# A change to a kernel

A Trainium2 kernel in raw Bass. Each change is traced through the code before it is run; then its result is given, and at the end why.

## The inputs

The reference program's inputs, by name, type and shape:

~~~text
L0_attn_query: float32 [32, 256, 128]
L0_attn_W_qkv: float32 [384, 128]
L0_attn_b_qkv: float32 [384]
L0_attn_W_out: float32 [128, 128]
L0_attn_b_out: float32 [128]
L0_attn_quantum_weights: float32 [4, 8, 8]
L0_attn_photonic_phases: float32 [16, 128]
L0_attn_entanglement_gates: float32 [3, 8, 4]
L0_attn_superposition_logits: float32 [4]
L0_ffn_w_gate: int32 [384, 128]
L0_ffn_w_up: int32 [384, 128]
L0_ffn_w_down: int32 [128, 384]
L1_attn_Wq: float32 [128, 128]
L1_attn_Wk: float32 [128, 128]
L1_attn_Wv: float32 [128, 128]
L1_attn_Wo: float32 [128, 128]
L1_ffn_Wg: float32 [8, 128]
L1_ffn_W1: float32 [8, 128, 512]
L1_ffn_b1: float32 [8, 512]
L1_ffn_W2: float32 [8, 512, 128]
L1_ffn_b2: float32 [8, 128]
~~~

## The kernel

This version passes the check below. Parts that the changes do not touch are left out, as marked.

~~~python
from contextlib import ExitStack
import concourse.bass as bass
from concourse import mybir
F32 = mybir.dt.float32
BF16 = mybir.dt.bfloat16
U32 = mybir.dt.uint32
I32 = mybir.dt.int32
ALU = mybir.AluOpType
ACT = mybir.ActivationFunctionType
AX = mybir.AxisListType.X
P = 128
T = 2
E = 128
NH, HD = 8, 16
NC = 4
DEPTH = 3
GW = (NH - 1) * HD
HID = 384
NCH = HID // P
H1N, DK = 16, 8
NPAIR = H1N // 2
NX, CAP, FF = 8, 64, 512
NF = FF // P
GRP = 8
EPS = 1e-5
SIGN = 0x80000000
MASKED = -1e30
TWO_PI = 6.283185307179586
PI_HALF = TWO_PI / 4
TURN_HI = 6.28125
TURN_LO = TWO_PI - TURN_HI
ROUND = 12582912.0
ARENA = 28768
DVE_A_STEPS = 35
DVE_B_STEPS = 34
POOL_ORDER = "A1B1A2B1A4B3A10B1"
ACT_ORDER = "A1B1A1B3A2B3A1B9A1B2A1B1A1B3A1B2A1B2"
PE_ORDER = "A1B1A1B35A3B1A1B1A1B1A1B2A3B2A1"
DVE_ORDER = "A3B3A1B1A3B9A1B1A4B1A4B1A8B14A25B2A1B5A2B5A1"
def build(nc, A, out):
    x_in = A["L0_attn_query"]
    B = x_in.shape[0]
    ROWS = min(P, B * NX)
    HALVES = B * NX // ROWS
    NG = B // GRP
    assert B % GRP == 0 and ROWS * HALVES == B * NX
    ctx = ExitStack()
    with ctx:
        def sb(name, shape, dt=F32):
            return ctx.enter_context(nc.sbuf_tensor(name, shape, dt))
        def psum(name, shape, dt=F32):
            return ctx.enter_context(nc.psum_tensor(name, shape, dt))
        sems = {}
        def S(name):
            if name not in sems:
                sems[name] = ctx.enter_context(nc.semaphore(name))
            return sems[name]
        arena = sb("arena", [P, ARENA])
        def carver():
            at = [0]
            def carve(name, shape, dt=F32):
                n = 1
                for s in shape[1:]:
                    n *= s
                words = n if dt != BF16 else n // 2
                a = arena[0:shape[0], at[0]:at[0] + words]
                at[0] += words
                assert at[0] <= ARENA, (name, at[0])
                if dt != F32:
                    a = a.bitcast(dt)
                names = "abcde"[:len(shape) - 1]
                return a if len(shape) == 2 else a.rearrange(
                    f"p ({' '.join(names)}) -> p {' '.join(names)}", **dict(zip(names, shape[1:])))
            return carve
        first, third = carver(), carver()
        x3_d = nc.dram_tensor("x3_scratch", (B, T * P, E), F32, kind="Internal").ap()
        xn4_d = nc.dram_tensor("xn4_scratch", (B, T * P, E), F32, kind="Internal").ap()
# ... lines 78 to 85 left out
        w1 = sb("w1", [P, NX, FF])
        w2 = sb("w2", [P, NX, NF, E])
        b1 = sb("b1", [P, NX, NF])
        b2_row = sb("b2_row", [1, NX, E])
        row = sb("row", [1, 632])
        rows = sb("rows", [P, 632])
        ones_row = sb("ones_row", [1, P])
        ident = sb("ident", [P, P])
        ident_b = sb("ident_b", [P, P], BF16)
        mask_qk = sb("mask_qk", [P, 2, P], BF16)
        mask_kq = sb("mask_kq", [P, 2, P], BF16)
        pick_head = sb("pick_head", [P, H1N, P], BF16)
        slot_ids = sb("slot_ids", [P, CAP])
        neg_half = sb("neg_half", [P, 48])
        spare = sb("spare", [P, 4])
        tiny = sb("tiny", [P, 1])
# ... lines 102 to 164 left out
        HG, VW = H1N // 2, 8 * DK + 8
# ... lines 166 to 180 left out
        gate_p_all = sb("gate_p_all", [P, T, B * NX])
        prod = first("prod", [P, T, 3, 1024])
        NWP = 3
        wprod = first("wprod", [P, NWP, 1024])
        p_exp = first("p_exp", [P, 2, 2, 384])
        slots = sb("slots", [P, T, B * NX])
        xn_pair = [third(f"xn_pair_{i}", [P, 2, T, E]) for i in range(2)]
        x3_pair = [third(f"x3_pair_{i}", [P, 2, T, E]) for i in range(2)]
        y_out = [third(f"y_out_{i}", [P, 2, T, E]) for i in range(2)]
        onehot_0 = third("onehot", [P, 2 * T * NX * CAP])
        weighted_0 = third("weighted", [P, T * NX * 2 * CAP])
        x_sel = third("x_sel", [P, NX, GRP, CAP])
        h_flat = third("h_act", [P, 2 * NF * GRP * CAP])
        h_act = h_flat.rearrange("p (a f n) -> p a f n", a=2, f=NF)
        HALF = 2 * T * NX * CAP
        onehot = [a.rearrange("p (b t n) -> p b t n", b=2, t=T) for a in (onehot_0, h_flat[:, 0:HALF])]
        weighted = [a.rearrange("p (t e n) -> p t e n", t=T, e=NX) for a in (weighted_0, h_flat[:, HALF:2 * HALF])]
        y_exp = third("y_exp", [P, NX, GRP // 2, E])
        spread_flat = third("spread", [P, GRP // 2 * T * NX * P])
        spread = spread_flat.rearrange("p (m t e n) -> p m t e n", m=GRP // 2, t=T, e=NX)
        start = carver()
        raw = start("raw", [P, 384])
        raw_out = start("raw_out", [P, 128])
# ... lines 204 to 215 left out
        choice = carver()
        g_rows = choice("g_rows", [P, HALVES, 256])
        g_left = choice("g_left", [P, HALVES, 256])
        g_mask = choice("g_mask", [P, HALVES, 256])
        g_rank = choice("g_rank", [P, HALVES, 256])
        g_one = choice("g_one", [P, 256])
        g_top = choice("g_top", [P, HALVES, 8])
        pa = psum("pa", [P, T, 512])
        pb = psum("pb", [P, 512])
        pc = psum("pc", [P, 512])
        pd = psum("pd", [P, 4, 512])
        pd_b = pd[:, :, :].bitcast(BF16)
        pc_b = pc[:, :].bitcast(BF16)
        def chain(sem, steps):
            n = [0]
            def link(eng, b, ins):
                n[0] += 1
                k = n[0]
                ins.then_inc(S(sem), 1)
                yield
                eng.wait_ge(S(sem), b * steps + k)
            return link, n
        def setup_sync(sp):
            def load(dst, src, name="w_in"):
                sp.dma_start(dst, src, allow_slow_non_contiguous=True).then_inc(S(name), 16)
            flat = lambda a, n: A[n].rearrange(a)
            load(row[:, 0:16], flat("a b -> (a b)", "L0_attn_photonic_phases")[0:15 * 129 + 1:129].rearrange("(o n) -> o n", o=1), "row_in")
# ... lines 243 to 257 left out
        W_IN = 10 * 16
        def setup_scalar_dma(act):
            act.dma_start(w1[:, :, :], A["L1_ffn_W1"].rearrange("e h f -> h e f")).then_inc(S("experts_in"), 16)
            act.dma_start(w2[:, :, :, :], A["L1_ffn_W2"].rearrange("e (c p) h -> p e c h", p=P)).then_inc(S("experts_in"), 16)
            with nc.allow_non_contiguous_dma("4096 single words, once"):
                act.dma_start(b1[:, :, :], A["L1_ffn_b1"].rearrange("e (c p) -> p e c", p=P)).then_inc(S("experts_in"), 16)
            act.dma_start(b2_row[:, :, :], A["L1_ffn_b2"].rearrange("(o e) h -> o e h", o=1)).then_inc(S("experts_in"), 16)
        EXPERTS_IN = 4 * 16
        def setup_gpsimd(g):
            def step(ins):
                ins.then_inc(S("pool_setup"), 1)
            step(g.memset(ident[:, :], 0.0))
            step(g.memset(ident_b[:, :], 0.0))
            step(g.memset(mask_qk[:, :, :], 0.0))
            step(g.memset(mask_kq[:, :, :], 0.0))
            step(g.memset(pick_head[:, :, :], 1.0))
            step(g.memset(neg_half[:, :], -0.5))
            step(g.memset(stack[:, :, :, :, :], 0.0))
            step(g.iota(slot_ids[:, :], [[1, CAP]], base=0, channel_multiplier=0, allow_small_or_imprecise_dtypes=True))
            g.wait_ge(S("pool_setup"), 8)
            for m in (ident, ident_b):
                step(g.affine_select(out=m[:, :], in_=m[:, :], compare_op=ALU.not_equal, fill=1.0, base=0,
                                     pattern=[[-1, P]], channel_multiplier=1))
            step(g.affine_select(out=mask_qk[:, :, :], in_=mask_qk[:, :, :], compare_op=ALU.is_ge, fill=MASKED, base=0,
                                 pattern=[[0, 2], [-1, P]], channel_multiplier=1))
            step(g.affine_select(out=mask_kq[:, :, :], in_=mask_kq[:, :, :], compare_op=ALU.is_ge, fill=MASKED, base=0,
                                 pattern=[[0, 2], [1, P]], channel_multiplier=-1))
            step(g.affine_select(out=pick_head[:, :, :], in_=pick_head[:, :, :], compare_op=ALU.is_ge, fill=0.0, base=0,
                                 pattern=[[-3, H1N], [0, P]], channel_multiplier=1))
            g.wait_ge(S("pool_setup"), 13)
            step(g.affine_select(out=pick_head[:, :, :], in_=pick_head[:, :, :], compare_op=ALU.is_ge, fill=0.0, base=2,
                                 pattern=[[3, H1N], [0, P]], channel_multiplier=-1))
            g.wait_ge(S("pool_setup"), 14)
        POOL_SETUP = 14
        def setup_vector(v):
            n = [0]
            def link(ins):
                n[0] += 1
                ins.then_inc(S("dve_setup"), 1)
                v.wait_ge(S("dve_setup"), n[0])
            link(v.memset(ones_row[:, :], 1.0))
# ... lines 299 to 341 left out
            link(v.tensor_reduce(tmp[:, 40:41], sl_v, AX, ALU.max))
            v.tensor_scalar(tmp[:, 44:48], sl_v, tmp[:, 40:41], None, ALU.subtract).then_inc(S("sup_off"), 1)
            v.wait_ge(S("sup_exp"), 1)
            link(v.tensor_reduce(tmp[:, 52:53], tmp[:, 48:52], AX, ALU.add))
# ... lines 346 to 351 left out
            link(v.tensor_scalar(scaled_up, raw_up.bitcast(I32), 1.0 / 127.0, None, ALU.mult))
            v.tensor_scalar(scaled_down, raw_down.bitcast(I32), 0.5 / 127.0, None, ALU.mult).then_inc(S("w_scaled"), 1)
            v.wait_ge(S("w_turned"), 1)
            link(v.tensor_copy(w_qkv_t[:, :], pd[:, 0, 0:384]))
# ... lines 356 to 362 left out
        def setup_scalar(act):
            act.wait_ge(S("angles"), 1)
            act.activation(sines, ang, ACT.Sin).then_inc(S("sines"), 1)
            act.wait_ge(S("sup_off"), 1)
            act.activation(tmp[:, 48:52], tmp[:, 44:48], ACT.Exp).then_inc(S("sup_exp"), 1)
            act.wait_ge(S("setup_done"), 1)
        def setup_tensor(pe):
            pe.wait_ge(S("row_in"), 6 * 16)
            pe.wait_ge(S("dve_setup"), 1)
            pe.matmul(pa[:, 0, 0:504], ones_row[:, :], row[:, 0:504], start=True, stop=True)
            pe.matmul(pa[:, 1, 0:128], ones_row[:, :], row[:, 504:632], start=True, stop=True).then_inc(S("rows_ps"), 1)
            pe.wait_ge(S("pool_setup"), POOL_SETUP)
            pe.wait_ge(S("w_scaled"), 1)
            for c in range(3):
                cs = slice(c * 128, c * 128 + 128)
                pe.transpose(pd[:, 0, cs], raw[:, cs], ident[:, :])
                pe.transpose(pd[:, 1, cs], scaled[:, cs], ident[:, :])
                pe.transpose(pd[:, 2, cs], scaled_up[:, cs], ident[:, :])
                pe.transpose(pd[:, 3, cs], scaled_down[:, cs], ident[:, :])
            pe.transpose(pb[:, 0:128], wout_s, ident[:, :])
            pe.transpose(pc[:, 0:NX], raw_route, ident[0:NX, 0:NX]).then_inc(S("w_turned"), 1)
            pe.wait_ge(S("setup_done"), 1)
        heads = lambda a, n=NH: a.rearrange("p (i d) -> p i d", d=HD)
        def norm_apply(v, src, mv, rstd, dst, done):
            for t in range(T):
                v.tensor_scalar(dst[:, t, :], src[:, t, :], mv[:, t, 0:1], rstd[:, t:t + 1],
                                ALU.subtract, ALU.mult).then_inc(S(done), 1)
        link_a, count_a = chain("dve_a", DVE_A_STEPS)
        link_b, count_b = chain("dve_b", DVE_B_STEPS)
        def vector_a(v, b):
            count_a[0] = 0
            L = lambda ins: link_a(v, b, ins)
# ... lines 395 to 406 left out
            v.wait_ge(S("dve_a"), b * DVE_A_STEPS + 4)
            v.tensor_scalar(var_a[:, :], mv_a[:, :, 1], EPS, None, ALU.add).then_inc(S("a_var"), 1)
            yield
            v.wait_ge(S("a_rstd"), b + 1)
# ... lines 411 to 417 left out
            yield from L(v.tensor_reduce(ssq[:, :], qkv_sq[:, :].rearrange("p (g d) -> p g d", d=HD), AX, ALU.add))
            v.tensor_scalar(ssq[:, :], ssq[:, :], 1e-24, None, ALU.max).then_inc(S("a_ssq"), 1)
            yield
            v.wait_ge(S("a_rnorm"), 2 * b + 1)
            rn = rnorm[:, :].rearrange("p (t g) -> p t g", t=T)
            q4 = qkv[:, :, :].rearrange("p t (g d) -> p t g d", d=HD)
            v.tensor_tensor(state[:, 0, :, :, :].rearrange("p t k (i d) -> p t (k i) d", d=HD), q4[:, :, 0:16, :],
                            rn[:, :, 0:16].unsqueeze(3).broadcast_to([P, T, 16, HD]), ALU.mult).then_inc(S("a_state"), 1)
            st = state[:, :, :, :, :].rearrange("p c t k n -> p c (t k) n")
            st8 = state[:, :, :, :, :].rearrange("p c t k n -> p (c t k) n")
# ... lines 428 to 512 left out
        def prod4(t, k):
            return prod[:, t, k, :].rearrange("p (i j d) -> p i j d", i=NH, d=HD)
        def over_j(a):
            return heads(a).unsqueeze(2).broadcast_to([P, NH, NH, HD])
        def over_i(a):
            return heads(a).unsqueeze(1).broadcast_to([P, NH, NH, HD])
        def vector_clip(v, b, t):
            v.wait_ge(S("a_mag"), 2 * b + t + 1)
            yield from link_a(v, b, v.tensor_scalar(mag[:, t, :], mag[:, t, :], 1e-6, 1.0, ALU.max, ALU.min))
            v.scalar_tensor_tensor(clipped[:, t, :].bitcast(U32), pa[:, t, :].bitcast(U32), SIGN,
                                   mag[:, t, :].bitcast(U32), ALU.bitwise_and, ALU.bitwise_or).then_inc(S("a_clip"), 1)
# ... lines 524 to 635 left out
        def vector_b(v, b):
            count_b[0] = 0
            L = lambda ins: link_b(v, b, ins)
# ... lines 639 to 707 left out
        def part(p, k):
            return p[:, k, :, :].rearrange("p t (h d) -> p (t h) d", d=DK)
        def put(k, first, n, step, p):
            return (stack[:, k, :, first:first + (n - 1) * step + 1:step, :],
                    part(p, k).unsqueeze(2).broadcast_to([P, T * H1N, n, DK]))
        def gpsimd_norm(g, b, n):
            g.wait_ge(S("b_var"), 3 * b + n + 1)
            g.tensor_tensor(rstd_b[:, :], var_b[:, :], neg_half[:, 0:2], ALU.pow).then_inc(S("b_rstd"), 1)
# ... lines 716 to 731 left out
        def scalar_xnt(act, b, n):
            act.wait_ge(S("b_xnt"), 3 * b + n + 1)
            act.activation(xnt_b[:, :], pc[:, 0:256], ACT.Copy).then_inc(S("b_xnts"), 1)
        def scalar_b(act, b):
# ... lines 736 to 771 left out
            act.activation(max_t[:, 0:256], pc_b[:, 768:1024], ACT.Copy)
            act.activation(max_t[:, 256:384], pc_b[:, 896:1024], ACT.Copy).then_inc(S("b_mts"), 1)
            for h in range(NPAIR):
                s = h % 2
# ... lines 776 to 781 left out
            act.wait_ge(S("b_pv"), 8 * b + 8)
            act.activation(o_raw[0:VW, :], pc[0:VW, :], ACT.Copy).then_inc(S("b_oraw"), 1)
            yield
            act.wait_ge(S("b_ot"), b + 1)
            act.activation(o_t[:, :], pd[:, 0, 0:256], ACT.Copy).then_inc(S("b_ots"), 1)
            yield
            scalar_xnt(act, b, 2)
# ... lines 789 to 792 left out
        def tensor_xnt(pe, b, n):
            pe.wait_ge(S("b_xn"), 6 * b + 2 * n + 2)
            pe.transpose(pc[:, 0:128], xn_b[:, 0, :], ident[:, :])
            pe.transpose(pc[:, 128:256], xn_b[:, 1, :], ident[:, :]).then_inc(S("b_xnt"), 1)
            yield
            pe.wait_ge(S("b_xnts"), 3 * b + n + 1)
        def tensor_b(pe, b):
# ... lines 800 to 831 left out
            def qk(k, h, t0, n=1):
                lo = 64 * (h % 2)
                return stack_t[lo:lo + 48, k, h // 2, t0 * P:(t0 + n) * P]
# ... lines 835 to 837 left out
            def on_diagonal(o):
                return o.rearrange("p (a n) -> p a n", n=P)[:, 0:3:2, :]
# ... lines 840 to 854 left out
            def scores(h2):
                if h2 >= 2:
                    pe.wait_ge(S("b_e"), 8 * b + h2 - 1)
                for h in (2 * h2, 2 * h2 + 1):
                    o = pd[:, 2 * (h2 % 2) + h % 2, :]
                    pe.matmul(on_diagonal(o), ident_b[:, :], mask_kq[:, :, :], start=True, stop=False, skip_group_check=True)
                    pe.matmul(o[:, 0:384], pick_head[:, h, :], max_t[:, :], start=False, stop=False, skip_group_check=True)
                    pe.matmul(o[:, 0:256], qk(1, h, 0), qk(0, h, 0, 2), start=False, stop=True, skip_group_check=True)
                    mm = pe.matmul(o[:, 256:384], qk(1, h, 1), qk(0, h, 1), start=False, stop=True, skip_group_check=True)
                mm.then_inc(S("b_s2"), 1)
            def values(h2):
                pe.wait_ge(S("b_e"), 8 * b + h2 + 1)
                for h in (2 * h2, 2 * h2 + 1):
                    p = p_exp[:, h2 % 2, h % 2, :]
                    g, j = divmod(h, HG)
                    v_of = lambda t: v_pad[:, 2 * t + g, j * VW:j * VW + VW]
                    o = pc[0:VW, g * 256:g * 256 + 256]
                    pe.matmul(o, v_of(0), p[:, 0:256], start=(j == 0), stop=False, skip_group_check=True)
                    mm = pe.matmul(o[:, 128:256], v_of(1), p[:, 256:384], start=False, stop=(j == HG - 1), skip_group_check=True)
                mm.then_inc(S("b_pv"), 1)
# ... lines 875 to 892 left out
            pe.transpose(pd[:, 0, 0:128], o_n[:, 0, :], ident[:, :])
            pe.transpose(pd[:, 0, 128:256], o_n[:, 1, :], ident[:, :]).then_inc(S("b_ot"), 1)
            yield
            pe.wait_ge(S("b_ots"), b + 1)
# ... lines 897 to 907 left out
        def sync_a(sp, b):
            sp.wait_ge(S("x_taken"), b)
            sp.dma_start(x_land[:, :, :], tiles(x_in[b])).then_inc(S("x_in"), 16)
        def sync_b(sp, b):
            sp.wait_ge(S("x3_ready"), b + 1)
            sp.dma_start(tiles(x3_d[b]), x3[:, :, :]).then_inc(S("x3_gone"), 16)
            sp.wait_ge(S("b_xn"), 6 * b + 6)
            sp.dma_start(tiles(xn4_d[b]), xn_b[:, :, :]).then_inc(S("xn4_gone"), 16)
        def vector_choose(v):
            n = [0]
            def link(ins):
                n[0] += 1
                ins.then_inc(S("dve_choose"), 1)
                v.wait_ge(S("dve_choose"), n[0])
            v.wait_ge(S("rows_turned"), 1)
            R = ROWS
            for h in range(HALVES):
                link(v.tensor_copy(g_rows[0:R, h, :], pd[0:R, h, 0:256]))
            link(v.memset(g_one, 1.0))
            src = g_rows
            for k in range(CAP // 8):
                for h in range(HALVES):
                    v.max(g_top[0:R, h, :], src[0:R, h, :]).then_inc(S("dve_choose"), 1)
                    n[0] += 1
                v.wait_ge(S("dve_choose"), n[0])
                for h in range(HALVES):
                    v.match_replace(g_left[0:R, h, :], g_top[0:R, h, :], src[0:R, h, :], -1.0).then_inc(S("dve_choose"), 1)
                    n[0] += 1
                v.wait_ge(S("dve_choose"), n[0])
                src = g_left
            for h in range(HALVES):
                link(v.tensor_scalar(g_mask[0:R, h, :], g_left[0:R, h, :], 0.0, None, ALU.is_lt))
                link(v.tensor_tensor_scan(g_rank[0:R, h, :], g_one[0:R, :], g_mask[0:R, h, :], 0.0, ALU.mult, ALU.add))
                link(v.tensor_tensor(g_rank[0:R, h, :], g_rank[0:R, h, :], g_mask[0:R, h, :], ALU.mult))
                link(v.tensor_scalar(g_rank[0:R, h, :], g_rank[0:R, h, :], -1.0, None, ALU.add))
            v.tensor_copy(g_top[0:R, 0, 0:1], g_one[0:R, 0:1]).then_inc(S("ranks"), 1)
            v.wait_ge(S("slots_turned"), 1)
            for t in range(T):
                for h in range(HALVES):
                    link(v.tensor_copy(slots[:, t, h * R:h * R + R], pd[:, 2 + t, h * 128:h * 128 + R]))
            v.tensor_copy(spare[:, 3:4], g_one[:, 0:1]).then_inc(S("chosen"), 1)
            v.wait_ge(S("chosen"), 1)
        def tensor_choose(pe):
            pe.wait_ge(S("b_gate"), B)
            R = ROWS
            for h in range(HALVES):
                for t in range(T):
                    mm = pe.transpose(pd[0:R, h, t * P:t * P + P], gate_p_all[:, t, h * R:h * R + R], ident[:, :])
            mm.then_inc(S("rows_turned"), 1)
            pe.wait_ge(S("ranks"), 1)
            for t in range(T):
                for h in range(HALVES):
                    mm = pe.transpose(pd[:, 2 + t, h * 128:h * 128 + R], g_rank[0:R, h, t * P:t * P + P], ident[0:R, 0:R])
            mm.then_inc(S("slots_turned"), 1)
        NM = GRP // 2
        PAIRS_FREE = {"c_sel": 3, "c_turned": 5, "c_added": 2, "out_gone_0": 1, "out_gone_1": 1}
        def load_xn(sp, g, m):
            sp.wait_ge(S("c_sel"), 2 * (g * NM + m) + 1)
            sp.dma_start(xn_pair[m % 2].rearrange("p b t e -> p (b t) e"), pairs(xn4_d, g, m)).then_inc(S(f"c_xn_in_{m % 2}"), 16)
        def load_x3(sp, g, m):
            sp.wait_ge(S("c_added"), g * NM + m + 1)
            sp.dma_start(x3_pair[m % 2].rearrange("p b t e -> p (b t) e"), pairs(x3_d, g, m)).then_inc(S(f"c_x3_in_{m % 2}"), 16)
        def store_out(sp, g, m):
            sp.wait_ge(S("c_added"), g * NM + m + 3)
            sp.dma_start(pairs(out, g, m), y_out[m % 2].rearrange("p b t e -> p (b t) e")).then_inc(S(f"out_gone_{m % 2}"), 16)
        def sync_experts(sp, g, last):
            for m in range(2, NM):
                load_xn(sp, g, m)
            load_x3(sp, g, 0)
            load_x3(sp, g, 1)
            if not last:
                load_xn(sp, g + 1, 0)
                load_xn(sp, g + 1, 1)
            for m in range(NM):
                store_out(sp, g, m)
                if m + 2 < NM:
                    load_x3(sp, g, m + 2)
        def pairs(d, g, m):
            flat = d.rearrange("b (t p) e -> p (b t) e", p=P)
            return flat[:, bass.ds(g * (GRP * T) + m * 2 * T, 2 * T), :]
        def oh(a, b):
            return a[:, b, :, :].rearrange("p t (e s) -> p t e s", s=CAP)
        def gate_columns(g, m, b):
            return bass.ds(g * (GRP * NX) + (2 * m + b) * NX, NX)
        def vector_experts(v, g):
            def make_onehot(m):
                v.wait_ge(S("c_sel"), 2 * NM * g + 2 * m + 1)
                for b in range(2):
                    where = slots[:, :, gate_columns(g, m, b)].unsqueeze(3).broadcast_to([P, T, NX, CAP])
                    v.tensor_tensor(oh(onehot[m % 2], b), slot_ids[:, :].unsqueeze(1).unsqueeze(1).broadcast_to([P, T, NX, CAP]),
                                    where, ALU.is_equal).then_inc(S("c_onehot"), 1)
            def keep_spread(m):
                for k in range(4):
                    v.wait_ge(S("c_turned"), 4 * NM * g + 4 * m + k + 6)
                    v.tensor_copy(spread_flat[:, m * 2048 + k * 512:m * 2048 + k * 512 + 512], pd[:, k, :]).then_inc(S("c_spread"), 1)
            make_onehot(0)
            for m in range(NM):
                if m + 1 < NM:
                    make_onehot(m + 1)
                keep_spread(m)
            for e in range(NX):
                v.wait_ge(S("c_y"), NX * g + e + 1)
                v.tensor_copy(y_exp[:, e, :, :].rearrange("p m n -> p (m n)"), pa[:, e % 2, :]).then_inc(S("c_yexp"), 1)
            for m in range(NM):
                v.wait_ge(S(f"c_x3_in_{m % 2}"), 16 * (NM // 2 * g + m // 2) + 16)
                v.wait_ge(S("c_scattered"), NM * g + m + 1)
                v.wait_ge(S(f"out_gone_{m % 2}"), 16 * (NM // 2 * g + m // 2) + 1)
                for b, bank in enumerate(banks(m)):
                    y = v.tensor_tensor(y_out[m % 2][:, b, :, :].rearrange("p t e -> p (t e)"),
                                        x3_pair[m % 2][:, b, :, :].rearrange("p t e -> p (t e)"), bank[:, 0:256], ALU.add)
                y.then_inc(S("c_added"), 1)
        def banks(m):
            return (pc, pb) if m % 2 == 0 else (pd[:, 0, :], pd[:, 1, :])
        def gpsimd_experts(gp, g):
            for m in range(NM):
                gp.wait_ge(S("c_turned"), 4 * NM * g + 4 * m + 1)
                for b in range(2):
                    weight = gate_p_all[:, :, gate_columns(g, m, b)].unsqueeze(3).broadcast_to([P, T, NX, CAP])
                    gp.wait_ge(S("c_onehot"), 2 * NM * g + 2 * m + b + 1)
                    gp.tensor_tensor(weighted[m % 2][:, :, :, b * CAP:b * CAP + CAP], oh(onehot[m % 2], b), weight,
                                     ALU.mult).then_inc(S("c_weighted"), 1)
        def scalar_experts(act, g):
            for m in range(NM):
                for b in range(2):
                    act.wait_ge(S("c_sel"), GRP * g + 2 * m + b + 4)
                    act.activation(x_sel[:, :, 2 * m + b, :], pa[:, b, :].rearrange("p (e s) -> p e s", s=CAP),
                                   ACT.Copy).then_inc(S("c_xsel"), 1)
            for e in range(NX):
                for f in range(NF):
                    act.wait_ge(S("c_h"), NX * NF * g + NF * e + f + 1)
                    if f == 0 and e >= 2:
                        act.wait_ge(S("c_y"), NX * g + e - 1)
                    act.activation(h_act[:, e % 2, f, :], pd[:, f, :], ACT.Gelu_apprx_tanh, bias=b1[:, e, f:f + 1])\
                        .then_inc(S("c_gelu"), 1)
        def tensor_experts(pe, g):
            for m in range(NM):
                pe.wait_ge(S(f"c_xn_in_{m % 2}"), 16 * (NM // 2 * g + m // 2) + 16)
                pe.wait_ge(S("c_onehot"), 2 * NM * g + 2 * m + 2)
                for b in range(2):
                    if m:
                        pe.wait_ge(S("c_xsel"), GRP * g + 2 * m + b - 1)
                    for t in range(T):
                        mm = pe.matmul(pa[:, b, :], xn_pair[m % 2][:, b, t, :], onehot[m % 2][:, b, t, :],
                                       start=(t == 0), stop=(t == T - 1))
                    mm.then_inc(S("c_sel"), 1)
                pe.wait_ge(S("c_weighted"), 2 * NM * g + 2 * m + 2)
                if m:
                    pe.wait_ge(S("c_spread"), 4 * NM * g + 4 * m)
                else:
                    pe.wait_ge(S("c_added"), NM * g + 2)
                for k in range(4):
                    for j in range(4):
                        t, e = divmod(4 * k + j, NX)
                        mm = pe.transpose(pd[:, k, j * P:j * P + P], weighted[m % 2][:, t, e, :], ident[:, :])
                    mm.then_inc(S("c_turned"), 1)
            pe.wait_ge(S("c_xsel"), GRP * g + GRP)
            pe.wait_ge(S("c_spread"), 4 * NM * g + 4 * NM)
            def up(e):
                for f in range(NF):
                    if e:
                        pe.wait_ge(S("c_gelu"), NX * NF * g + NF * (e - 1) + f + 1)
                    pe.matmul(pd[:, f, :], w1[:, e, f * P:f * P + P], x_sel[:, e, :, :].rearrange("p b s -> p (b s)"),
                              start=True, stop=True).then_inc(S("c_h"), 1)
            def down(e):
                pe.wait_ge(S("c_gelu"), NX * NF * g + NF * e + NF)
                if e >= 2:
                    pe.wait_ge(S("c_yexp"), NX * g + e - 1)
                for m in range(NM):
                    o = pa[:, e % 2, m * E:m * E + E]
                    pe.matmul(o, ones_row[:, :], b2_row[:, e, :], start=True, stop=False)
                    for f in range(NF):
                        mm = pe.matmul(o, h_act[:, e % 2, f, m * P:m * P + P], w2[:, e, f, :], start=False, stop=(f == NF - 1))
                mm.then_inc(S("c_y"), 1)
            for e in range(NX + 1):
                if e < NX:
                    up(e)
                if e:
                    down(e - 1)
            pe.wait_ge(S("c_yexp"), NX * g + NX)
            for m in range(NM):
                pe.wait_ge(S("c_added"), NM * g + m + 1)
                for t in range(T):
                    for e in range(NX):
                        for b, bank in enumerate(banks(m)):
                            lo = b * CAP
                            mm = pe.matmul(bank[:, t * E:t * E + E], spread[lo:lo + CAP, m, t, e, :],
                                           y_exp[lo:lo + CAP, e, m, :], start=(e == 0), stop=(e == NX - 1))
                mm.then_inc(S("c_scattered"), 1)
        def pieces_of(order):
            runs = order.replace("A", " A").replace("B", " B").split()
            return "".join(r[0] * int(r[1:]) for r in runs)
        def both(stage_a, stage_b, eng, b, order):
            run = {"A": stage_a(eng, b), "B": stage_b(eng, b - 1)}
            for s in pieces_of(order):
                next(run[s])
            assert all(next(r, None) is None for r in run.values())
        def alone(stage, eng, b):
            for _ in stage(eng, b):
                pass
        def sequences(stage_a, stage_b, eng, order):
            alone(stage_a, eng, 0)
            with eng.Fori(1, B) as b:
                both(stage_a, stage_b, eng, b, order)
            alone(stage_b, eng, B - 1)
        block = ctx.enter_context(nc.Block())
        @block.sync
        def _(sp):
            setup_sync(sp)
            sp.dma_start(x_land[:, :, :], tiles(x_in[0])).then_inc(S("x_in"), 16)
            with sp.Fori(1, B) as b:
                sync_a(sp, b)
                sync_b(sp, b - 1)
            sync_b(sp, B - 1)
            sp.wait_ge(S("x3_gone"), 16 * B + 1)
            sp.wait_ge(S("xn4_gone"), 16 * B + 1)
            sp.wait_ge(S("chosen"), 1)
            load_xn(sp, 0, 0)
            load_xn(sp, 0, 1)
            if NG > 1:
                with sp.Fori(0, NG - 1) as g:
                    sync_experts(sp, g, False)
            sync_experts(sp, NG - 1, True)
            for i in range(2):
                sp.wait_ge(S(f"out_gone_{i}"), 16 * (NM // 2) * NG + 1)
        @block.gpsimd
        def _(g):
            setup_gpsimd(g)
            sequences(gpsimd_a, gpsimd_b, g, POOL_ORDER)
            g.wait_ge(S("chosen"), 1)
            with g.Fori(0, NG) as group:
                gpsimd_experts(g, group)
        @block.scalar
        def _(act):
            setup_scalar_dma(act)
            setup_scalar(act)
            act.wait_ge(S("pool_setup"), POOL_SETUP)
            sequences(scalar_a, scalar_b, act, ACT_ORDER)
            act.wait_ge(S("experts_in"), EXPERTS_IN)
            with act.Fori(0, NG) as g:
                scalar_experts(act, g)
        @block.tensor
        def _(pe):
            setup_tensor(pe)
            sequences(tensor_a, tensor_b, pe, PE_ORDER)
            tensor_choose(pe)
            pe.wait_ge(S("experts_in"), EXPERTS_IN)
            with pe.Fori(0, NG) as g:
                tensor_experts(pe, g)
        @block.vector
        def _(v):
            setup_vector(v)
            for name in ("x3_gone", "xn4_gone"):
                v.sem_inc(S(name), 1)
            for name, count in PAIRS_FREE.items():
                v.sem_inc(S(name), count)
            v.wait_ge(S("pool_setup"), POOL_SETUP)
            sequences(vector_a, vector_b, v, DVE_ORDER)
            vector_choose(v)
            with v.Fori(0, NG) as g:
                vector_experts(v, g)
_INS = ["L0_attn_query", "L0_attn_W_qkv", "L0_attn_b_qkv", "L0_attn_W_out", "L0_attn_b_out",
# ... lines 1169 to 1172 left out
def kernel(**inputs):
# ... lines 1174 to 1179 left out
    for name in _INS:
        a = _np.ascontiguousarray(inputs[name])
        arrays[f"in_{name}"] = a
        args[name] = nc.dram_tensor(f"in_{name}", a.shape, _mybir.dt.from_np(a.dtype), kind="ExternalInput").ap()
    shape = inputs["L0_attn_query"].shape
    out = nc.dram_tensor("out_x", shape, _mybir.dt.float32, kind="ExternalOutput").ap()
# ... lines 1186 to 1189 left out
~~~

## The check

Each version is built for the chip and then run in the instruction-level simulator with its race detector on. The run must end, and the outputs must be finite and agree with the reference within bounds. A version can fail by a data race, a semaphore race, a deadlock, NaN or inf, wrong values, a read of memory that it has not written, or a refusal by the build. The simulator fills memory that was never written with NaN and refuses most reads of bytes that still belong to an earlier tile.

## Change 1, to the kernel above

~~~diff
--- before.py
+++ after.py
@@ -86,7 +86,7 @@
         w1 = sb("w1", [P, NX, FF])
         w2 = sb("w2", [P, NX, NF, E])
         b1 = sb("b1", [P, NX, NF])
-        b2_row = sb("b2_row", [1, NX, E])
+        b2_row = sb("b2_row", [1, NX * E])
         row = sb("row", [1, 632])
         rows = sb("rows", [P, 632])
         ones_row = sb("ones_row", [1, P])
@@ -95,7 +95,6 @@
         mask_qk = sb("mask_qk", [P, 2, P], BF16)
         mask_kq = sb("mask_kq", [P, 2, P], BF16)
         pick_head = sb("pick_head", [P, H1N, P], BF16)
-        slot_ids = sb("slot_ids", [P, CAP])
         neg_half = sb("neg_half", [P, 48])
         spare = sb("spare", [P, 4])
         tiny = sb("tiny", [P, 1])
@@ -183,21 +182,19 @@
         NWP = 3
         wprod = first("wprod", [P, NWP, 1024])
         p_exp = first("p_exp", [P, 2, 2, 384])
-        slots = sb("slots", [P, T, B * NX])
-        xn_pair = [third(f"xn_pair_{i}", [P, 2, T, E]) for i in range(2)]
+        x_rows = [third(f"x_rows_{i}", [P, NX, E]) for i in range(2)]
         x3_pair = [third(f"x3_pair_{i}", [P, 2, T, E]) for i in range(2)]
         y_out = [third(f"y_out_{i}", [P, 2, T, E]) for i in range(2)]
-        onehot_0 = third("onehot", [P, 2 * T * NX * CAP])
-        weighted_0 = third("weighted", [P, T * NX * 2 * CAP])
         x_sel = third("x_sel", [P, NX, GRP, CAP])
-        h_flat = third("h_act", [P, 2 * NF * GRP * CAP])
-        h_act = h_flat.rearrange("p (a f n) -> p a f n", a=2, f=NF)
-        HALF = 2 * T * NX * CAP
-        onehot = [a.rearrange("p (b t n) -> p b t n", b=2, t=T) for a in (onehot_0, h_flat[:, 0:HALF])]
-        weighted = [a.rearrange("p (t e n) -> p t e n", t=T, e=NX) for a in (weighted_0, h_flat[:, HALF:2 * HALF])]
+        h_act = third("h_act", [P, 2, NF, GRP * CAP])
         y_exp = third("y_exp", [P, NX, GRP // 2, E])
-        spread_flat = third("spread", [P, GRP // 2 * T * NX * P])
-        spread = spread_flat.rearrange("p (m t e n) -> p m t e n", m=GRP // 2, t=T, e=NX)
+        spread = third("spread", [P, GRP // 2, NX, T * P])
+        b2_all = third("b2_all", [P, NX, E])
+        token_ids = third("token_ids", [P, T * P])
+        row_of_batch = third("row_of_batch", [P, B // 2, NX])
+        chosen_at = third("chosen_at", [P, B // 2 * NX])
+        chosen_row = third("chosen_row", [P, B // 2 * NX], U32)
+        chosen_gate = third("chosen_gate", [P, B // 2 * NX])
         start = carver()
         raw = start("raw", [P, 384])
         raw_out = start("raw_out", [P, 128])
@@ -216,10 +213,9 @@
         choice = carver()
         g_rows = choice("g_rows", [P, HALVES, 256])
         g_left = choice("g_left", [P, HALVES, 256])
-        g_mask = choice("g_mask", [P, HALVES, 256])
-        g_rank = choice("g_rank", [P, HALVES, 256])
-        g_one = choice("g_one", [P, 256])
-        g_top = choice("g_top", [P, HALVES, 8])
+        g_val = choice("g_val", [P, HALVES, CAP])
+        g_at = choice("g_at", [P, HALVES, CAP], U32)
+        g_twice = choice("g_twice", [P, HALVES, 2, 2 * CAP])
         pa = psum("pa", [P, T, 512])
         pb = psum("pb", [P, 512])
         pc = psum("pc", [P, 512])
@@ -261,7 +257,7 @@
             act.dma_start(w2[:, :, :, :], A["L1_ffn_W2"].rearrange("e (c p) h -> p e c h", p=P)).then_inc(S("experts_in"), 16)
             with nc.allow_non_contiguous_dma("4096 single words, once"):
                 act.dma_start(b1[:, :, :], A["L1_ffn_b1"].rearrange("e (c p) -> p e c", p=P)).then_inc(S("experts_in"), 16)
-            act.dma_start(b2_row[:, :, :], A["L1_ffn_b2"].rearrange("(o e) h -> o e h", o=1)).then_inc(S("experts_in"), 16)
+            act.dma_start(b2_row[:, :], A["L1_ffn_b2"].rearrange("(o e) h -> o (e h)", o=1)).then_inc(S("experts_in"), 16)
         EXPERTS_IN = 4 * 16
         def setup_gpsimd(g):
             def step(ins):
@@ -273,8 +269,7 @@
             step(g.memset(pick_head[:, :, :], 1.0))
             step(g.memset(neg_half[:, :], -0.5))
             step(g.memset(stack[:, :, :, :, :], 0.0))
-            step(g.iota(slot_ids[:, :], [[1, CAP]], base=0, channel_multiplier=0, allow_small_or_imprecise_dtypes=True))
-            g.wait_ge(S("pool_setup"), 8)
+            g.wait_ge(S("pool_setup"), 7)
             for m in (ident, ident_b):
                 step(g.affine_select(out=m[:, :], in_=m[:, :], compare_op=ALU.not_equal, fill=1.0, base=0,
                                      pattern=[[-1, P]], channel_multiplier=1))
@@ -284,11 +279,11 @@
                                  pattern=[[0, 2], [1, P]], channel_multiplier=-1))
             step(g.affine_select(out=pick_head[:, :, :], in_=pick_head[:, :, :], compare_op=ALU.is_ge, fill=0.0, base=0,
                                  pattern=[[-3, H1N], [0, P]], channel_multiplier=1))
-            g.wait_ge(S("pool_setup"), 13)
+            g.wait_ge(S("pool_setup"), 12)
             step(g.affine_select(out=pick_head[:, :, :], in_=pick_head[:, :, :], compare_op=ALU.is_ge, fill=0.0, base=2,
                                  pattern=[[3, H1N], [0, P]], channel_multiplier=-1))
-            g.wait_ge(S("pool_setup"), 14)
-        POOL_SETUP = 14
+            g.wait_ge(S("pool_setup"), 13)
+        POOL_SETUP = 13
         def setup_vector(v):
             n = [0]
             def link(ins):
@@ -923,30 +918,38 @@
             R = ROWS
             for h in range(HALVES):
                 link(v.tensor_copy(g_rows[0:R, h, :], pd[0:R, h, 0:256]))
-            link(v.memset(g_one, 1.0))
             src = g_rows
             for k in range(CAP // 8):
+                top = slice(8 * k, 8 * k + 8)
                 for h in range(HALVES):
-                    v.max(g_top[0:R, h, :], src[0:R, h, :]).then_inc(S("dve_choose"), 1)
+                    v.max(g_val[0:R, h, top], src[0:R, h, :]).then_inc(S("dve_choose"), 1)
                     n[0] += 1
                 v.wait_ge(S("dve_choose"), n[0])
                 for h in range(HALVES):
-                    v.match_replace(g_left[0:R, h, :], g_top[0:R, h, :], src[0:R, h, :], -1.0).then_inc(S("dve_choose"), 1)
+                    v.max_index(g_at[0:R, h, top], g_val[0:R, h, top], src[0:R, h, :]).then_inc(S("dve_choose"), 1)
+                    n[0] += 1
+                v.wait_ge(S("dve_choose"), n[0])
+                for h in range(HALVES):
+                    v.match_replace(g_left[0:R, h, :], g_val[0:R, h, top], src[0:R, h, :], -1.0).then_inc(S("dve_choose"), 1)
                     n[0] += 1
                 v.wait_ge(S("dve_choose"), n[0])
                 src = g_left
             for h in range(HALVES):
-                link(v.tensor_scalar(g_mask[0:R, h, :], g_left[0:R, h, :], 0.0, None, ALU.is_lt))
-                link(v.tensor_tensor_scan(g_rank[0:R, h, :], g_one[0:R, :], g_mask[0:R, h, :], 0.0, ALU.mult, ALU.add))
-                link(v.tensor_tensor(g_rank[0:R, h, :], g_rank[0:R, h, :], g_mask[0:R, h, :], ALU.mult))
-                link(v.tensor_scalar(g_rank[0:R, h, :], g_rank[0:R, h, :], -1.0, None, ALU.add))
-            v.tensor_copy(g_top[0:R, 0, 0:1], g_one[0:R, 0:1]).then_inc(S("ranks"), 1)
-            v.wait_ge(S("slots_turned"), 1)
-            for t in range(T):
-                for h in range(HALVES):
-                    link(v.tensor_copy(slots[:, t, h * R:h * R + R], pd[:, 2 + t, h * 128:h * 128 + R]))
-            v.tensor_copy(spare[:, 3:4], g_one[:, 0:1]).then_inc(S("chosen"), 1)
-            v.wait_ge(S("chosen"), 1)
+                for kind, got in enumerate((g_at, g_val)):
+                    v.tensor_copy(g_twice[0:R, h, kind, :].rearrange("p (b s) -> p b s", b=2),
+                                  got[0:R, h, :].unsqueeze(1).broadcast_to([R, 2, CAP])).then_inc(S("listed"), 1)
+            v.wait_ge(S("lists_turned"), 1)
+            for kind, dst in enumerate((chosen_at, chosen_gate)):
+                for odd in range(2):
+                    half = slice(odd * CAP, odd * CAP + CAP)
+                    link(v.tensor_copy(dst[half, :].rearrange("p (m e) -> p m e", e=NX),
+                                       pd[half, 2 + kind, 0:B * NX].rearrange("p (m b e) -> p m b e", b=2, e=NX)[:, :, odd, :]))
+            v.wait_ge(S("numbers"), 3)
+            v.tensor_tensor(chosen_row[:, :], chosen_at[:, :], row_of_batch[:, :, :].rearrange("p m e -> p (m e)"),
+                            ALU.add).then_inc(S("chosen"), 1)
+            v.wait_ge(S("b2_turned"), 1)
+            for i in range(2):
+                link(v.tensor_copy(b2_all[:, i * 4:i * 4 + 4, :].rearrange("p e h -> p (e h)"), pa[:, i, :]))
         def tensor_choose(pe):
             pe.wait_ge(S("b_gate"), B)
             R = ROWS
@@ -954,30 +957,27 @@
                 for t in range(T):
                     mm = pe.transpose(pd[0:R, h, t * P:t * P + P], gate_p_all[:, t, h * R:h * R + R], ident[:, :])
             mm.then_inc(S("rows_turned"), 1)
-            pe.wait_ge(S("ranks"), 1)
-            for t in range(T):
+            pe.wait_ge(S("x1_ready"), B)
+            pe.wait_ge(S("experts_in"), EXPERTS_IN)
+            for i in range(2):
+                mm = pe.matmul(pa[:, i, :], ones_row[:, :], b2_row[:, i * 512:i * 512 + 512], start=True, stop=True)
+            mm.then_inc(S("b2_turned"), 1)
+            pe.wait_ge(S("listed"), 2 * HALVES)
+            for kind in range(2):
                 for h in range(HALVES):
-                    mm = pe.transpose(pd[:, 2 + t, h * 128:h * 128 + R], g_rank[0:R, h, t * P:t * P + P], ident[0:R, 0:R])
-            mm.then_inc(S("slots_turned"), 1)
+                    mm = pe.transpose(pd[:, 2 + kind, h * 128:h * 128 + R], g_twice[0:R, h, kind, :], ident[0:R, 0:R])
+            mm.then_inc(S("lists_turned"), 1)
         NM = GRP // 2
-        PAIRS_FREE = {"c_sel": 3, "c_turned": 5, "c_added": 2, "out_gone_0": 1, "out_gone_1": 1}
-        def load_xn(sp, g, m):
-            sp.wait_ge(S("c_sel"), 2 * (g * NM + m) + 1)
-            sp.dma_start(xn_pair[m % 2].rearrange("p b t e -> p (b t) e"), pairs(xn4_d, g, m)).then_inc(S(f"c_xn_in_{m % 2}"), 16)
+        PAIRS_FREE = {"c_added": 2, "out_gone_0": 1, "out_gone_1": 1}
         def load_x3(sp, g, m):
             sp.wait_ge(S("c_added"), g * NM + m + 1)
             sp.dma_start(x3_pair[m % 2].rearrange("p b t e -> p (b t) e"), pairs(x3_d, g, m)).then_inc(S(f"c_x3_in_{m % 2}"), 16)
         def store_out(sp, g, m):
             sp.wait_ge(S("c_added"), g * NM + m + 3)
             sp.dma_start(pairs(out, g, m), y_out[m % 2].rearrange("p b t e -> p (b t) e")).then_inc(S(f"out_gone_{m % 2}"), 16)
-        def sync_experts(sp, g, last):
-            for m in range(2, NM):
-                load_xn(sp, g, m)
+        def sync_experts(sp, g):
             load_x3(sp, g, 0)
             load_x3(sp, g, 1)
-            if not last:
-                load_xn(sp, g + 1, 0)
-                load_xn(sp, g + 1, 1)
             for m in range(NM):
                 store_out(sp, g, m)
                 if m + 2 < NM:
@@ -985,29 +985,34 @@
         def pairs(d, g, m):
             flat = d.rearrange("b (t p) e -> p (b t) e", p=P)
             return flat[:, bass.ds(g * (GRP * T) + m * 2 * T, 2 * T), :]
-        def oh(a, b):
-            return a[:, b, :, :].rearrange("p t (e s) -> p t e s", s=CAP)
-        def gate_columns(g, m, b):
-            return bass.ds(g * (GRP * NX) + (2 * m + b) * NX, NX)
+        def gpsimd_numbers(gp):
+            gp.wait_ge(S("b_gate"), B)
+            gp.iota(token_ids[:, :], [[1, T * P]], base=0, channel_multiplier=0, allow_small_or_imprecise_dtypes=True)\
+                .then_inc(S("numbers"), 1)
+            for odd in range(2):
+                half = slice(odd * CAP, odd * CAP + CAP)
+                gp.wait_ge(S("numbers"), odd + 1)
+                gp.iota(row_of_batch[half, :, :], [[2 * T * P, B // 2], [0, NX]], base=odd * T * P, channel_multiplier=0,
+                        allow_small_or_imprecise_dtypes=True).then_inc(S("numbers"), 1)
+        def gpsimd_gather(gp, k):
+            m = k % NM
+            if k >= 2:
+                gp.wait_ge(S("c_turned"), 2 * (k - 2) + 2)
+            for e in range(NX):
+                c = k * NX + e
+                gp.indirect_dma_start(x_rows[m % 2][:, e, :], None, xn4_d.rearrange("b n e -> (b n) e"),
+                                      bass.IndirectOffsetOnAxis(ap=chosen_row[:, c:c + 1], axis=0)).then_inc(S(f"c_rows_in_{m % 2}"), 16)
         def vector_experts(v, g):
-            def make_onehot(m):
-                v.wait_ge(S("c_sel"), 2 * NM * g + 2 * m + 1)
-                for b in range(2):
-                    where = slots[:, :, gate_columns(g, m, b)].unsqueeze(3).broadcast_to([P, T, NX, CAP])
-                    v.tensor_tensor(oh(onehot[m % 2], b), slot_ids[:, :].unsqueeze(1).unsqueeze(1).broadcast_to([P, T, NX, CAP]),
-                                    where, ALU.is_equal).then_inc(S("c_onehot"), 1)
-            def keep_spread(m):
-                for k in range(4):
-                    v.wait_ge(S("c_turned"), 4 * NM * g + 4 * m + k + 6)
-                    v.tensor_copy(spread_flat[:, m * 2048 + k * 512:m * 2048 + k * 512 + 512], pd[:, k, :]).then_inc(S("c_spread"), 1)
-            make_onehot(0)
             for m in range(NM):
-                if m + 1 < NM:
-                    make_onehot(m + 1)
-                keep_spread(m)
+                for e in range(NX):
+                    c = bass.ds(g * (NM * NX) + m * NX + e, 1)
+                    ins = v.tensor_scalar(spread[:, m, e, :], token_ids[:, :], chosen_at[:, c], chosen_gate[:, c],
+                                          ALU.is_equal, ALU.mult)
+                ins.then_inc(S("c_spread"), 1)
             for e in range(NX):
                 v.wait_ge(S("c_y"), NX * g + e + 1)
-                v.tensor_copy(y_exp[:, e, :, :].rearrange("p m n -> p (m n)"), pa[:, e % 2, :]).then_inc(S("c_yexp"), 1)
+                v.tensor_tensor(y_exp[:, e, :, :], pa[:, e % 2, :].rearrange("p (m n) -> p m n", m=NM),
+                                b2_all[:, e, :].unsqueeze(1).broadcast_to([P, NM, E]), ALU.add).then_inc(S("c_yexp"), 1)
             for m in range(NM):
                 v.wait_ge(S(f"c_x3_in_{m % 2}"), 16 * (NM // 2 * g + m // 2) + 16)
                 v.wait_ge(S("c_scattered"), NM * g + m + 1)
@@ -1018,20 +1023,14 @@
                 y.then_inc(S("c_added"), 1)
         def banks(m):
             return (pc, pb) if m % 2 == 0 else (pd[:, 0, :], pd[:, 1, :])
-        def gpsimd_experts(gp, g):
-            for m in range(NM):
-                gp.wait_ge(S("c_turned"), 4 * NM * g + 4 * m + 1)
-                for b in range(2):
-                    weight = gate_p_all[:, :, gate_columns(g, m, b)].unsqueeze(3).broadcast_to([P, T, NX, CAP])
-                    gp.wait_ge(S("c_onehot"), 2 * NM * g + 2 * m + b + 1)
-                    gp.tensor_tensor(weighted[m % 2][:, :, :, b * CAP:b * CAP + CAP], oh(onehot[m % 2], b), weight,
-                                     ALU.mult).then_inc(S("c_weighted"), 1)
+        def row_bank(m, i):
+            return pa[:, i, :] if m % 2 == 0 else pd[:, 2 + i, :]
         def scalar_experts(act, g):
             for m in range(NM):
-                for b in range(2):
-                    act.wait_ge(S("c_sel"), GRP * g + 2 * m + b + 4)
-                    act.activation(x_sel[:, :, 2 * m + b, :], pa[:, b, :].rearrange("p (e s) -> p e s", s=CAP),
-                                   ACT.Copy).then_inc(S("c_xsel"), 1)
+                for i in range(2):
+                    act.wait_ge(S("c_turned"), GRP * g + 2 * m + i + 1)
+                    act.activation(x_sel[:, 4 * i:4 * i + 4, 2 * m:2 * m + 2, :].rearrange("p e b s -> p e (b s)"),
+                                   row_bank(m, i).rearrange("p (e n) -> p e n", e=4), ACT.Copy).then_inc(S("c_xsel"), 1)
             for e in range(NX):
                 for f in range(NF):
                     act.wait_ge(S("c_h"), NX * NF * g + NF * e + f + 1)
@@ -1041,27 +1040,15 @@
                         .then_inc(S("c_gelu"), 1)
         def tensor_experts(pe, g):
             for m in range(NM):
-                pe.wait_ge(S(f"c_xn_in_{m % 2}"), 16 * (NM // 2 * g + m // 2) + 16)
-                pe.wait_ge(S("c_onehot"), 2 * NM * g + 2 * m + 2)
-                for b in range(2):
-                    if m:
-                        pe.wait_ge(S("c_xsel"), GRP * g + 2 * m + b - 1)
-                    for t in range(T):
-                        mm = pe.matmul(pa[:, b, :], xn_pair[m % 2][:, b, t, :], onehot[m % 2][:, b, t, :],
-                                       start=(t == 0), stop=(t == T - 1))
-                    mm.then_inc(S("c_sel"), 1)
-                pe.wait_ge(S("c_weighted"), 2 * NM * g + 2 * m + 2)
-                if m:
-                    pe.wait_ge(S("c_spread"), 4 * NM * g + 4 * m)
-                else:
-                    pe.wait_ge(S("c_added"), NM * g + 2)
-                for k in range(4):
-                    for j in range(4):
-                        t, e = divmod(4 * k + j, NX)
-                        mm = pe.transpose(pd[:, k, j * P:j * P + P], weighted[m % 2][:, t, e, :], ident[:, :])
+                pe.wait_ge(S(f"c_rows_in_{m % 2}"), 16 * NX * (NM // 2 * g + m // 2) + 16 * NX)
+                for i in range(2):
+                    if m >= 2:
+                        pe.wait_ge(S("c_xsel"), GRP * g + 2 * (m - 2) + i + 1)
+                    for e in range(4):
+                        mm = pe.transpose(row_bank(m, i)[:, e * P:e * P + P], x_rows[m % 2][:, 4 * i + e, :], ident[:, :])
                     mm.then_inc(S("c_turned"), 1)
             pe.wait_ge(S("c_xsel"), GRP * g + GRP)
-            pe.wait_ge(S("c_spread"), 4 * NM * g + 4 * NM)
+            pe.wait_ge(S("c_added"), NM * g + NM + 2)
             def up(e):
                 for f in range(NF):
                     if e:
@@ -1074,9 +1061,8 @@
                     pe.wait_ge(S("c_yexp"), NX * g + e - 1)
                 for m in range(NM):
                     o = pa[:, e % 2, m * E:m * E + E]
-                    pe.matmul(o, ones_row[:, :], b2_row[:, e, :], start=True, stop=False)
                     for f in range(NF):
-                        mm = pe.matmul(o, h_act[:, e % 2, f, m * P:m * P + P], w2[:, e, f, :], start=False, stop=(f == NF - 1))
+                        mm = pe.matmul(o, h_act[:, e % 2, f, m * P:m * P + P], w2[:, e, f, :], start=(f == 0), stop=(f == NF - 1))
                 mm.then_inc(S("c_y"), 1)
             for e in range(NX + 1):
                 if e < NX:
@@ -1084,13 +1070,14 @@
                 if e:
                     down(e - 1)
             pe.wait_ge(S("c_yexp"), NX * g + NX)
+            pe.wait_ge(S("c_spread"), NM * g + NM)
             for m in range(NM):
                 pe.wait_ge(S("c_added"), NM * g + m + 1)
                 for t in range(T):
                     for e in range(NX):
                         for b, bank in enumerate(banks(m)):
                             lo = b * CAP
-                            mm = pe.matmul(bank[:, t * E:t * E + E], spread[lo:lo + CAP, m, t, e, :],
+                            mm = pe.matmul(bank[:, t * E:t * E + E], spread[lo:lo + CAP, m, e, t * P:t * P + P],
                                            y_exp[lo:lo + CAP, e, m, :], start=(e == 0), stop=(e == NX - 1))
                 mm.then_inc(S("c_scattered"), 1)
         def pieces_of(order):
@@ -1121,21 +1108,19 @@
             sp.wait_ge(S("x3_gone"), 16 * B + 1)
             sp.wait_ge(S("xn4_gone"), 16 * B + 1)
             sp.wait_ge(S("chosen"), 1)
-            load_xn(sp, 0, 0)
-            load_xn(sp, 0, 1)
-            if NG > 1:
-                with sp.Fori(0, NG - 1) as g:
-                    sync_experts(sp, g, False)
-            sync_experts(sp, NG - 1, True)
+            with sp.Fori(0, NG) as g:
+                sync_experts(sp, g)
             for i in range(2):
                 sp.wait_ge(S(f"out_gone_{i}"), 16 * (NM // 2) * NG + 1)
         @block.gpsimd
         def _(g):
             setup_gpsimd(g)
             sequences(gpsimd_a, gpsimd_b, g, POOL_ORDER)
+            gpsimd_numbers(g)
             g.wait_ge(S("chosen"), 1)
-            with g.Fori(0, NG) as group:
-                gpsimd_experts(g, group)
+            g.wait_ge(S("xn4_gone"), 16 * B + 1)
+            for k in range(NG * NM):
+                gpsimd_gather(g, k)
         @block.scalar
         def _(act):
             setup_scalar_dma(act)
~~~

### Trace

1. The diff, hunk by hunk.
- `b2_row` becomes `[1, NX * E]`. `slot_ids` and `slots` go.
- `third`: `x_rows` replaces `xn_pair`; onehot and weighted go. `spread` is now `[P, 4, NX, 256]`. New: `b2_all`, `token_ids`, `row_of_batch`, `chosen_at`, `chosen_row` (U32), `chosen_gate`.
- `choice`: `g_val`, `g_at` (U32) and `g_twice` replace the rank buffers.
- Setup: one iota leaves `pool_setup`; its counts become 7, 12, 13.
- `vector_choose` lists positions and values; semaphores `listed`, `lists_turned`, `numbers`, `b2_turned`. `tensor_choose` broadcasts b2 into `pa`.
- `PAIRS_FREE` keeps only `c_added` 2 and the two `out_gone` entries. `load_xn` goes.
- New `gpsimd_numbers` and `gpsimd_gather`, with `c_rows_in_0/1`.
- `vector_experts`, `scalar_experts`, `tensor_experts`: spread by `tensor_scalar`, rows transposed into `row_bank`, b2 added by Vector, and new PE waits.
- Sync and gpsimd blocks: new loops.

2. Are the setup counts right? There are seven memsets, so `wait_ge(..., 7)`. Two ident selects, two masks and one pick_head make 12, and the last select makes 13. `POOL_SETUP = 13` agrees.

3. Space in `third`, in words: x_rows 2048, x3_pair 1024, y_out 1024, x_sel 4096, h_act 4096, y_exp 4096, spread 8192, b2_all 1024, token_ids 256. The sum is 25856. The four remaining tensors take 4B words each, 16B together. The room to 28768 is 2912 words, enough up to B = 182. The word limit is asserted in `carve`.

4. Does `choice` clash with `x_rows` at offset 0? Gathers start after `chosen`, which Vector raises after waiting for `lists_turned`. By then PE has read `g_twice`, and the g_ buffers are finished with. Closed by `g.wait_ge(S("chosen"), 1)`.

5. Does the choice chain order its own reads? For each k, `max`, `max_index` and `match_replace` each end in a wait on `dve_choose`, and `max_index` reads `src` before the replacement. The two copies per half give `listed` = 2*HALVES, matching PE's wait. The transpose puts slot s on partitions s and 64+s, and Vector picks the even or odd batch by `[:, :, odd, :]` on the same partitions. `chosen_row` adds 512m + 256*odd to the token index, within B*256 rows. `numbers` reaches 3 before the read. Writers of `token_ids` and `row_of_batch` start after `b_gate` = B; which `first` buffers lie beneath them, and who still uses those, is partly left out.

6. Gather counts. For pair k, eight DMAs add 16 each to `c_rows_in_{m % 2}`. PE waits 128 for m=0, 256 for m=2, and 384 for g=1, m=0. Could pair k+2 fill a count meant for k? Pair k+2 waits for `c_turned` >= 2k+2, raised only after PE passed pair k's full count. The Trainium skill's DMA page says only the full count means landed data, and the full count is what PE waits for. No mixing.

7. `x_sel`: four transposes of 128 columns fill each `row_bank(m, i)`. ACT waits `c_turned` >= 8g + 2m + i + 1 and copies into batches 2m and 2m+1. Bank reuse at m=2 waits `c_xsel` >= 8g + i + 1, which is the copy of m=0, bank i. These agree.

8. PSUM `pa` at the first group: after `chosen`, Vector copies `pa[:, i, :]` to `b2_all`. PE's first transposes write `pa` after `c_rows_in_0` >= 128. Does a wait on PE cover Vector's b2 copies? `chosen` is raised before them, and for m < 2 there is no `c_xsel` wait. No printed line orders these copies before PE's write. The PSUM page warns that two engines on one bank and quadrant at once collide. Here the gather's descriptor generation and eight DMAs must finish first, against two copies of 512 words already next on Vector. The overlap is therefore unlikely in time, but the order is not expressed. This stays a possible race.

9. Now the PE waits after the row transposes: `pe.wait_ge(S("c_xsel"), GRP * g + GRP)`. ACT raises 8 per group, so 8 at g=0. This is met.

10. Next: `pe.wait_ge(S("c_added"), NM * g + NM + 2)`. At g=0 this asks for 4 + 2 = 6. Increments of `c_added`: Vector's start count from `PAIRS_FREE`, 2, and `y.then_inc(S("c_added"), 1)` once per m in `vector_experts`. At g=0 the semaphore holds 2 at this point. Can Vector supply the other four first? In group 0 it runs spread (needing no PE), then `v.wait_ge(S("c_y"), NX * g + e + 1)`, which asks for 1 at e=0. `c_y` comes only from `down(0)` on PE, which stands after the wait for 6. The adds come still later, behind `c_scattered`, which PE also raises after this wait.

11. Does some other line raise `c_added`? `load_x3` and `store_out` only wait on it, and `PAIRS_FREE` is added once. The left-out stage parts precede `vector_experts`, and the name belongs to this phase. The removed line was `pe.wait_ge(S("c_added"), NM * g + 2)`, asking for 2 at g=0 and 6 at g=1: the previous group's adds. The new count asks for the present group's four adds before its own up-projections. The scatter wait `NM * g + m + 1` still uses the earlier convention, which confirms that 2 is the start offset.

12. The cycle: PE waits on `c_added` 6; Vector waits on `c_y` 1; ACT waits on `c_h` 1, raised by `up(0)` after PE's wait. Sync has issued both x3 loads (waits 1 and 2) and stops at `c_added` >= 3 in `store_out`. Gpsimd finishes or waits on later `c_turned`. Nobody can move, on any schedule.

13. Remaining places. `spread` of group g+1 is written after Vector has waited for all four `c_scattered`, so reuse is ordered. `b2_all` and `chosen_gate` are written behind `link` waits. The scalar operands `chosen_at[:, c]` and `chosen_gate[:, c]` are both fp32, so they have the same dtype, as the Vector page requires of two pointer scalars. `c_spread` is raised once per m, and PE waits for 4g + 4.

14. Weighing: the unordered b2 read against PE's `pa` write is met earlier in the program, but is a possible conflict that the long gather normally keeps apart. The wait for 6 with only 2 available is certain in group 0. The forecast is a deadlock in the first expert group, with a data-race report on `pa` the next most likely outcome.

Verdict before the run: it deadlocks (chance of passing: 3 in 100).

### Result

The version failed with a data race.

~~~text
PsumBankConflict: PSUM bank conflict (core 0): PE WRITE(pa) and the earlier DVE READ(pa) both use PSUM bank 0, partitions 0-31, and nothing orders them: the earlier instruction is DVE instruction #3997 and engine PE is only synchronized with DVE instructions through #3996.
Prior Instruction I-3211 : DVE TensorCopy wait:S[b2_turned]>=1 out=[dt.float32@arena_set+24576:[[28768, 128], [1, 512]]] in=[dt.float32@pa_set:[[1024, 128], [1, 512]]]  update:S[dve_choose]++1
Current Instruction I-1869 :  PE Matmult wait:S[c_rows_in_0]>=R[PE_tmp_1866] out=[dt.float32@pa_set:[[1024, 128], [1, 128]]] in=[dt.float32@ident_set:[[128, 128], [1, 128]], dt.float32@arena_set:[[28768, 128], [1, 128]]] start_tensor_calc=True stop_tensor_calc=True is_transpose=True tile_size=(128, 128) tile_position=(0, 0) 
~~~

## Trying a fix

Step 8 found it: `#3997`, I-3211, is the first `b2_all` copy (`arena_set+24576`); `chosen` before it, likely `#3996`, bounds what the gathers and `c_rows_in_0` order before I-1869. Raising `chosen` after the copies closes that chain. Step 10's wait for 6 also returns to 2.

~~~diff
--- before.py
+++ after.py
@@ -946,9 +946,9 @@
                                        pd[half, 2 + kind, 0:B * NX].rearrange("p (m b e) -> p m b e", b=2, e=NX)[:, :, odd, :]))
             v.wait_ge(S("numbers"), 3)
-            v.tensor_tensor(chosen_row[:, :], chosen_at[:, :], row_of_batch[:, :, :].rearrange("p m e -> p (m e)"),
-                            ALU.add).then_inc(S("chosen"), 1)
             v.wait_ge(S("b2_turned"), 1)
             for i in range(2):
                 link(v.tensor_copy(b2_all[:, i * 4:i * 4 + 4, :].rearrange("p e h -> p (e h)"), pa[:, i, :]))
+            v.tensor_tensor(chosen_row[:, :], chosen_at[:, :], row_of_batch[:, :, :].rearrange("p m e -> p (m e)"),
+                            ALU.add).then_inc(S("chosen"), 1)
         def tensor_choose(pe):
             pe.wait_ge(S("b_gate"), B)
@@ -1049,5 +1049,5 @@
                     mm.then_inc(S("c_turned"), 1)
             pe.wait_ge(S("c_xsel"), GRP * g + GRP)
-            pe.wait_ge(S("c_added"), NM * g + NM + 2)
+            pe.wait_ge(S("c_added"), NM * g + 2)
             def up(e):
                 for f in range(NF):
~~~

Both copies end in `link` waits before `chosen`, so the gathers and then PE's `c_rows_in_0` wait cover them. No cycle arises: PE raises `b2_turned` before waiting for `listed`. The `c_added` count asks for 2 in group 0 and 6 in group 1, the previous group's adds, so `pd` banks 0 and 1 are free. No space or semaphore total changes. The remaining risk is an expert phase that has not yet run, and left-out lines beneath the arena; a pass is likely. Chance of passing: 85 in 100.

The patched version passed the check.

The run confirms that the two changes together pass in the simulator; the patched version was not run on a chip. Raising `chosen` after both copies gives PE a real order. It is more than needed: the gathers and the first `x3` loads, which use neither `pa` nor `b2_all`, now wait for the copies too. The failing version stopped before the `c_added` wait, and no run tested that hunk alone, so it rests on the arithmetic.

## Why change 1 failed

The rule comes from the message: same bank and partitions, "nothing orders them". Before the change Vector read no `pa` in its choosing phase, and the first `pa` write of the expert phase stood behind `c_onehot`, raised by Vector after that phase; the change added the read and removed that wait. By the Trainium skill's PSUM page two such accesses collide only when they coincide; a PE write that came before the read would put other values into `b2_all` without a collision. Whether the gather is always late enough on a chip was not run, so harm is possible but unsettled.

The trace in hindsight. Step 8 found the exact pair and wrote "the order is not expressed", but discounted it in the same sentence: "The overlap is therefore unlikely in time". Step 14 repeated this, calling it "a possible conflict that the long gather normally keeps apart". What went unchecked was whether the detector weighs elapsed time. The message objects to a missing order, and that order is missing on every schedule: `link` signals only `dve_choose`, and PE never waits on it. Step 14 also noted that this place comes earlier in the program, since PE issues the transposes before `pe.wait_ge(S("c_added"), NM * g + NM + 2)`, so the race had to rank first.

The deadlock of steps 10 to 12 follows from the printed code, but no run showed it: the race stopped the check first. The patched version does not have it: its wait is `NM * g + 2`.

To carry over. When a result is read from PSUM after the semaphore that releases the next phase, check that a wait, or a chain of waits through other engines, covers that read before another engine reuses the bank on the same partitions; under a race detector a missing order counts even if a slow transfer seems to keep the accesses apart.
